# A change to a kernel

A Trainium2 kernel in Tile for eight cores. Each change is traced through the code before it is run; then its result is given, and at the end why.

## The inputs

From the reference program:

~~~python
kernel_name = 'mk_recurrent_d1_jaxref_r4_e6720c'
~~~

The reference program's inputs, by name, type and shape, before any split over the cores:

~~~text
L0_attn_x: bfloat16 [1, 2048, 512]
L0_attn_W_DQ: bfloat16 [128, 512]
L0_attn_W_UQ: bfloat16 [2048, 128]
L0_attn_W_QR: bfloat16 [1024, 128]
L0_attn_W_DKV: bfloat16 [128, 512]
L0_attn_W_UK: bfloat16 [2048, 128]
L0_attn_W_UV: bfloat16 [2048, 128]
L0_attn_W_KR: bfloat16 [64, 512]
L0_attn_W_O: bfloat16 [512, 2048]
L0_ffn_weight: bfloat16 [512, 512]
L0_ffn_lora_A: bfloat16 [8, 16, 512]
L0_ffn_lora_B: bfloat16 [8, 512, 16]
L0_ffn_router_w: bfloat16 [8, 512]
~~~

## The kernel

This version passes the check below.

~~~python
import math
import ml_dtypes
import numpy as np
import concourse.bass as bass
import concourse.tile as tile
from concourse import mybir
BF = mybir.dt.bfloat16
F32 = mybir.dt.float32
ALU = mybir.AluOpType
ACT = mybir.ActivationFunctionType
ENG = mybir.EngineType
GROUP = [list(range(8))]
D = 512
H = 16
NQ = 256
SCALE = 1.0 / math.sqrt(192.0)
CLIP = 80.0
PIECES = ((3, 0), (2, 0), (1, 0), (0, 1), (0, 0))
HI = math.exp(CLIP * SCALE)
LO = math.exp(-CLIP * SCALE)
def input_shard_spec():
    eight = ("core_a", "core_b", "hbm")
    return {
        "L0_attn_W_UQ": (eight, None),
        "L0_attn_W_UK": (eight, None),
        "L0_attn_W_QR": (eight, None),
        "L0_attn_W_UV": (eight, None),
        "L0_attn_W_O": (None, eight),
        "L0_ffn_weight": (eight, None),
    }
def _consts():
    bf = ml_dtypes.bfloat16
    ident = np.eye(128)
    p = np.zeros((64, 64))
    prot = np.zeros((64, 64))
    for j in range(32):
        p[2 * j, j] = 1
        p[2 * j + 1, 32 + j] = 1
        prot[2 * j + 1, j] = -1
        prot[2 * j, 32 + j] = 1
    perm2 = np.zeros((128, 256))
    for b in range(2):
        perm2[64 * b : 64 * b + 64, 64 * b : 64 * b + 64] = p
        perm2[64 * b : 64 * b + 64, 128 + 64 * b : 128 + 64 * b + 64] = prot
    permk = np.zeros((128, 128))
    permk[:64] = np.concatenate([p, prot], axis=1)
    fold = np.tile(np.eye(64), (2, 2))
    cb = np.concatenate([ident, perm2, permk, fold], axis=1).astype(bf)
    inv = 10000.0 ** (-np.arange(0, 64, 2, dtype=np.float32) / 64)
    f = inv[np.arange(128) % 32]
    cfk = np.zeros((8, 128, 256), np.float32)
    cfq = np.zeros((8, 128, 512), np.float32)
    cm = np.zeros((8, 128, 16), np.float32)
    for r in range(8):
        ang = (8 * np.arange(NQ) + r).astype(np.float32)[None, :] * f[:, None]
        cfq[r, :, :256] = np.cos(ang)
        cfq[r, :, 256:] = np.sin(ang)
        ang = (256 * r + np.arange(NQ)).astype(np.float32)[None, :] * f[:64, None]
        cfk[r] = np.concatenate([np.cos(ang), np.sin(ang)], axis=0)
        cm[r] = HI * ((8 * np.arange(16)[None, :] + r) >= np.arange(128)[:, None])
    return cb, cfk, cfq.astype(bf), cm.astype(bf)
def kernel(tc: tile.TileContext, ins: dict, outs: list) -> None:
    nc = tc.nc
    out = outs[0]
    a = {k.replace("L0_", ""): v[:] for k, v in ins.items()}
    cb_np, cfk_np, cfq_np, cm_np = _consts()
    cb_d = nc.inline_tensor(cb_np, name="cbt")
    cfk_d = nc.inline_tensor(cfk_np, name="cfkt")
    cfq_d = nc.inline_tensor(cfq_np, name="cfqt")
    cm_d = nc.inline_tensor(cm_np, name="cmt")
    pid = nc.sync.partition_id()
    with (
        tc.sbuf_pool(name="w", bufs=1) as w,
        tc.sbuf_pool(name="work", bufs=2) as wk,
        tc.psum_pool(name="ps", bufs=2) as ps,
    ):
        wall = w.tile([128, 8, 512], BF, name="wall")
        kc = w.tile([128, 8, NQ], BF, name="kc")
        kr = w.tile([128, 8, NQ], BF, name="kr")
        cn = w.tile([128, 8, NQ], BF, name="cn")
        wfall = w.tile([128, 8, 4, 64], BF, name="wfall")
        bm = w.tile([128, 8, 2, D], BF, name="bm")
        yall = [w.tile([128, 8, 256 if c else 128], BF, name=f"yall{c}{v}") for c, v in PIECES]
        with (
            tc.collective(
                replica_groups=GROUP,
                shared_outs=[t[:] for t in (wall, kc, kr, cn, wfall, bm, *yall)],
                sems=11,
            ) as cc,
            tc.manual_schedule(engines={ENG.PE, ENG.Activation, ENG.DVE, ENG.Pool, ENG.SP}),
        ):
            sems = iter(cc.sems)
            yall = dict(zip(PIECES, yall))
            body(tc, nc, cc, sems, a, out, w, wk, ps, pid,
                 (cb_d, cfk_d, cfq_d, cm_d), (wall, kc, kr, cn, wfall, bm, yall))
def body(tc, nc, cc, sems, a, out, w, wk, ps, pid, consts, shared):
    cb_d, cfk_d, cfq_d, cm_d = consts
    wall, kc, kr, cn, wfall, bm, yall = shared
    def send(dst, src, pattern):
        sem = next(sems)
        inc = cc.remote_dma_broadcast_einops(dst, src, remote_sem=sem, repeat=pattern)
        return lambda: cc.wait_inc(sem, inc, acquire=[dst])
    def load(eng, shape, name, src, dtype=BF):
        t = w.tile(shape, dtype, name=name)
        eng.dma_start(out=t[:], in_=src)
        return t
    def mine(src):
        return src[bass.ds(pid, 1)][0]
    heads = lambda ap: ap.rearrange("(h p) c -> p h c", p=128)
    x = a["attn_x"][0]
    cb = load(nc.scalar, [128, 640], "cb", cb_d[:])
    wdkv = load(nc.sync, [128, D], "wdkv", a["attn_W_DKV"])
    wkr = load(nc.scalar, [64, D], "wkr", a["attn_W_KR"])
    xk = w.tile([128, 2, D], BF, name="xk")
    xkv = x.rearrange("(r b p) d -> r b p d", b=2, r=8)
    for b in range(2):
        nc.sync.dma_start(out=xk[:, b, :], in_=xkv[bass.ds(pid, 1), b][0])
    wuk = load(nc.scalar, [128, 2, 128], "wuk", heads(a["attn_W_UK"]))
    xq = w.tile([128, 2, D], BF, name="xq")
    xqv = x.rearrange("(b p r) d -> r b p d", b=2, r=8)
    nc.sync.dma_start(out=xq[:, 1, :], in_=xqv[bass.ds(pid, 1), 1][0])
    wuq = load(nc.sync, [128, 2, 128], "wuq", heads(a["attn_W_UQ"]))
    wqr = load(nc.sync, [128, 128], "wqr", a["attn_W_QR"])
    cfk = load(nc.sync, [128, 256], "cfk", mine(cfk_d), F32)
    wdq = load(nc.sync, [128, D], "wdq", a["attn_W_DQ"])
    cfq = load(nc.sync, [128, 512], "cfq", mine(cfq_d))
    cm = load(nc.sync, [128, 16], "cm", mine(cm_d))
    nc.scalar.preload_act_table_set("natural_log_exp_and_others")
    ident = cb[:, 0:128]
    perm2 = cb[:, 128:384]
    permk = cb[0:64, 384:512]
    fold = cb[:, 512:640]
    ones = w.tile([128, 128], BF, name="ones")
    nc.gpsimd.memset(ones[:], 1.0)
    eps = w.tile([128, 1], F32, name="eps")
    nc.vector.memset(eps[:], 1e-5)
    def bank(dt=F32, tag="S"):
        return ps.tile([128, 512 if dt == F32 else 1024], dt, tag=tag, name=tag, bufs=dict(S=4, O=2, M=2)[tag])
    def small(dt=F32):
        return bank(dt)
    def misc(dt=F32):
        return bank(dt, "M")
    zero = w.tile([128, 256], BF, name="zero")
    nc.vector.memset(zero[:], 0.0)
    def warm(n):
        t = small()
        for _ in range(n):
            nc.tensor.matmul(t[:, 0:256], zero[:, 0:128], zero[:], start=True, stop=True)
    warm(12)
    flat = lambda t: t.rearrange("p a b -> p (a b)")
    wdkvT = w.tile([128, 4, 128], BF, name="wdkvT")
    t = small(BF)
    for k in range(4):
        nc.tensor.transpose(t[:, 128 * k : 128 * k + 128], wdkv[:, 128 * k : 128 * k + 128], ident)
    nc.scalar.copy(out=flat(wdkvT[:]), in_=t[:, 0:512])
    wkrT = w.tile([128, 4, 128], BF, name="wkrT")
    t = small()
    for k in range(4):
        nc.tensor.matmul(
            t[:, 128 * k : 128 * k + 128], wkr[:, 128 * k : 128 * k + 128], permk, start=True, stop=True
        )
    nc.scalar.copy(out=flat(wkrT[:]), in_=t[:])
    wme = w.tile([128, 512], BF, name="wme")
    twme = small()
    warm(6)
    for u in range(2):
        nc.tensor.matmul(
            twme[:, 128 * u : 128 * u + 128], wuq[:, u, :], wuk[:, u, :], start=True, stop=True
        )
    nc.tensor.matmul(twme[:, 256:512], wqr[:], perm2, start=True, stop=True)
    class Norm:
        def __init__(self, xt, name):
            self.x = xt
            self.st = w.tile([128, 2, 6], F32, name="st" + name)
            self.mv = w.tile([128, 2, 2], F32, name="mv" + name)
            self.rs = w.tile([128, 2], F32, name="rs" + name)
            self.xn = w.tile([128, 2, D], BF, name="xn" + name)
            self.xT = w.tile([128, 4, NQ], BF, name="xT" + name)
        def stats(self, b):
            nc.vector.bn_stats(out=self.st[:, b, :], in_=self.x[:, b, :])
        def aggr(self, *bs):
            for b in bs:
                nc.vector.bn_aggr(out=self.mv[:, b, :], in_=self.st[:, b, :])
        def rstd(self, bs):
            nc.scalar.activation(out=self.rs[:, bs], in_=self.mv[:, bs, 1], func=ACT.Ln, bias=eps[:])
            nc.scalar.activation(out=self.rs[:, bs], in_=self.rs[:, bs], func=ACT.Exp, scale=-0.5)
        def apply(self, *bs):
            for b in bs:
                nc.vector.tensor_scalar(
                    self.xn[:, b, :], self.x[:, b, :], self.mv[:, b, 0:1], self.rs[:, b : b + 1],
                    ALU.subtract, ALU.mult,
                )
        def transpose(self, b, copy, t):
            for k in range(4):
                nc.tensor.transpose(
                    t[:, 128 * k : 128 * k + 128], self.xn[:, b, 128 * k : 128 * k + 128], ident
                )
            copy(
                out=self.xT[:, :, 128 * b : 128 * b + 128],
                in_=t[:, 0:512].rearrange("p (a b) -> p a b", a=4),
            )
    nk, nq = Norm(xk, "k"), Norm(xq, "q")
    nk.stats(0)
    nk.stats(1)
    nk.aggr(0, 1)
    nk.rstd(slice(0, 2))
    nq.stats(1)
    nk.apply(0, 1)
    nq.aggr(1)
    nc.scalar.copy(out=wme[:], in_=twme[:])
    got_w = send(wall[:], wme[:], "R p f -> S p R f")
    warm(5)
    nk.transpose(0, nc.vector.tensor_copy, small(BF))
    nk.transpose(1, nc.scalar.copy, small(BF))
    nq.rstd(slice(1, 2))
    warm(4)
    kc_me = w.tile([128, NQ], BF, name="kc_me")
    kr_me = w.tile([128, NQ], BF, name="kr_me")
    cn_me = w.tile([128, NQ], BF, name="cn_me")
    t = small()
    for k in range(4):
        nc.tensor.matmul(t[:, 0:NQ], wkrT[:, k, :], nk.xT[:, k, :], start=k == 0, stop=k == 3)
    parts = wk.tile([128, NQ], BF, name="parts")
    nc.vector.tensor_tensor(parts[:], t[:, 0:NQ], cfk[:], ALU.mult)
    nq.apply(1)
    t = small()
    for k in range(4):
        nc.tensor.matmul(t[:, 0:NQ], wdkvT[:, k, :], nk.xT[:, k, :], start=k == 0, stop=k == 3)
    nc.scalar.copy(out=kc_me[:], in_=t[:, 0:NQ])
    got_kc = send(kc[:], kc_me[:], "R p f -> S p R f")
    t = small()
    nc.tensor.matmul(t[:, 0:NQ], fold, parts[:], start=True, stop=True)
    nc.scalar.copy(out=kr_me[:], in_=t[:, 0:NQ])
    got_kr = send(kr[:], kr_me[:], "R p f -> S p R f")
    first_late = cc.last_trigger
    t = small(BF)
    for b in range(2):
        nc.tensor.transpose(t[:, 128 * b : 128 * b + 128], kc_me[:, 128 * b : 128 * b + 128], ident)
    nc.scalar.copy(out=cn_me[:], in_=t[:, 0:256])
    got_cn = send(cn[:], cn_me[:], "R p f -> S p R f")
    def follow(dma):
        tc.add_manual_dep(
            dma.ins, first_late.ins.name,
            mybir.DependencyInfo(mybir.DependencyClass.Sync, mybir.DependencyReason.DATA),
            reason="after the keys",
        )
    follow(nc.sync.dma_start(out=xq[:, 0, :], in_=xqv[bass.ds(pid, 1), 0][0]))
    wf = w.tile([64, D], BF, name="wf")
    follow(nc.sync.dma_start(out=wf[:], in_=a["ffn_weight"]))
    la = load(nc.sync, [128, D], "la", a["ffn_lora_A"].rearrange("e r d -> (e r) d"))
    rw = load(nc.sync, [8, D], "rw", a["ffn_router_w"])
    wo = load(nc.sync, [128, 4, 256], "wo", a["attn_W_O"].rearrange("(t p) c -> p t c", p=128))
    wuv = load(nc.sync, [128, 2, 128], "wuv", heads(a["attn_W_UV"]))
    lb = w.tile([128, 4, 8, 16], BF, name="lb")
    for k in range(4):
        nc.sync.dma_start(
            out=lb[:, k],
            in_=a["ffn_lora_B"][:, 128 * k : 128 * k + 128, :].rearrange("e p r -> p e r"),
        )
    xe = w.tile([128, 4, 256], BF, name="xe")
    xev = x.rearrange("(c q r) (h e) -> r h q c e", c=4, r=8, h=2)
    for h in range(2):
        nc.sync.dma_start(out=xe[64 * h : 64 * h + 64], in_=xev[bass.ds(pid, 1), h][0])
    xs = w.tile([128, 2, 128], BF, name="xs")
    xsv = x[0:512].rearrange("(v q r) (h e) -> r h q v e", v=2, r=8, h=4)
    for h in range(4):
        nc.sync.dma_start(out=xs[32 * h : 32 * h + 32], in_=xsv[bass.ds(pid, 1), h][0])
    wdqT = w.tile([128, 4, 128], BF, name="wdqT")
    t = small(BF)
    for k in range(4):
        nc.tensor.transpose(t[:, 128 * k : 128 * k + 128], wdq[:, 128 * k : 128 * k + 128], ident)
    nc.scalar.copy(out=flat(wdqT[:]), in_=t[:, 0:512])
    nq.transpose(1, nc.vector.tensor_copy, small(BF))
    xqT = nq.xT
    cq = w.tile([128, NQ], BF, name="cq")
    def q_latent(b, t):
        for k in range(4):
            nc.tensor.matmul(
                t[:, 0:128], wdqT[:, k, :], xqT[:, k, 128 * b : 128 * b + 128], start=k == 0, stop=k == 3
            )
        nc.vector.tensor_copy(out=cq[:, 128 * b : 128 * b + 128], in_=t[:, 0:128])
    q_latent(1, small())
    got_w()
    qc = w.tile([128, H, NQ], BF, name="qc")
    qr = w.tile([128, 8, NQ], BF, name="qr")
    def q_content(c, g, tile_=misc):
        cols = slice(64 * c, 64 * c + 64)
        t = tile_()
        for u in range(8):
            nc.tensor.matmul(
                t[:, 64 * u : 64 * u + 64], wall[:, u, 128 * g : 128 * g + 128], cq[:, cols],
                start=True, stop=True,
            )
        yield
        (nc.vector.tensor_copy if g else nc.scalar.copy)(
            out=qc[:, 8 * g : 8 * g + 8, cols], in_=t[:].rearrange("p (h q) -> p h q", q=64)
        )
    def q_rope(c, g, tile_=misc):
        cols = slice(64 * c, 64 * c + 64)
        t = tile_()[:].rearrange("p (v u q) -> p v u q", v=2, u=4)
        for v in range(2):
            for u in range(4):
                nc.tensor.matmul(
                    t[:, v, u], wall[:, 4 * g + u, 256 + 128 * v : 384 + 128 * v], cq[:, cols],
                    start=True, stop=True,
                )
        yield
        parts = wk.tile([128, 2, 4, 64], BF, name="qparts")
        for v in range(2):
            nc.vector.tensor_tensor(
                parts[:, v], t[:, v],
                cfq[:, 256 * v + 64 * c : 256 * v + 64 * c + 64].unsqueeze(1).to_broadcast([128, 4, 64]),
                ALU.mult,
            )
        nc.vector.tensor_tensor(qr[:, 4 * g : 4 * g + 4, cols], parts[:, 0], parts[:, 1], ALU.add)
    def q_turn():
        nq.stats(0)
        nq.aggr(0)
        nq.rstd(slice(0, 1))
        yield
        nq.apply(0)
        yield
    def q_late():
        nq.transpose(0, nc.vector.tensor_copy, misc(BF))
        yield
    def q_late2():
        q_latent(0, misc())
        yield
    def run(*tasks):
        for t in tasks:
            next(t)
        for t in tasks:
            next(t, None)
    for g in range(2):
        run(q_content(3, g, small), q_rope(3, g, small))
    state = {}
    def share_ffn():
        wf_me = w.tile([128, 4, 64], BF, name="wf_me")
        t = misc(BF)
        for k in range(4):
            nc.tensor.transpose(
                t[:, 64 * k : 64 * k + 64], wf[:, 128 * k : 128 * k + 128], ident[0:64, 0:64]
            )
        yield
        nc.vector.tensor_copy(out=flat(wf_me[:]), in_=t[:, 0:256])
        state["wf"] = send(wfall[:], wf_me[:], "R p k f -> S p R k f")
    woT = w.tile([128, 2, D], BF, name="woT")
    b_me = w.tile([128, 2, D], BF, name="b_me")
    def turn_wo(u):
        t = misc(BF)
        for k in range(4):
            nc.tensor.transpose(t[:, 128 * k : 128 * k + 128], wo[:, k, 128 * u : 128 * u + 128], ident)
        yield
        nc.vector.tensor_copy(out=woT[:, u, :], in_=t[:, 0:512])
    def absorb_vo(u):
        t = misc()
        nc.tensor.matmul(t[:], wuv[:, u, :], woT[:, u, :], start=True, stop=True)
        yield
        nc.vector.tensor_copy(out=b_me[:, u, :], in_=t[:])
        if u == 1:
            state["bm"] = send(bm[:], b_me[:], "R p v f -> S p R v f")
    laT = w.tile([128, 4, 136], BF, name="laT")
    lbT = w.tile([128, D], BF, name="lbT")
    axT = w.tile([128, 2, 128], BF, name="axT")
    gate = w.tile([128, 4, 256], F32, name="gate")
    def turn_a():
        t = misc(BF)
        for k in range(4):
            nc.tensor.transpose(t[:, 136 * k : 136 * k + 128], la[:, 128 * k : 128 * k + 128], ident)
            nc.tensor.transpose(
                t[:, 136 * k + 128 : 136 * k + 136], rw[:, 128 * k : 128 * k + 128], ident[0:8, 0:8]
            )
        yield
        nc.vector.tensor_copy(out=flat(laT[:]), in_=t[:, 0:544])
    def turn_b():
        t = misc(BF)
        for u in range(4):
            nc.tensor.transpose(
                t[:, 128 * u : 128 * u + 128], lb[:, u].rearrange("p e r -> p (e r)"), ident
            )
        yield
        nc.vector.tensor_copy(out=lbT[:], in_=t[:, 0:512])
    ax = w.tile([128, 2, 8, 16], BF, name="ax")
    def route():
        t = misc()[:, 0:272].rearrange("p (b f) -> p b f", b=2)
        for b in range(2):
            for k in range(4):
                nc.tensor.matmul(
                    t[:, b], xqT[:, k, 128 * b : 128 * b + 128], laT[:, k, :], start=k == 0, stop=k == 3
                )
        yield
        lg = wk.tile([128, 2, 8], F32, name="lg")
        nc.vector.tensor_copy(out=lg[:], in_=t[:, :, 128:136])
        axu = wk.tile([128, 2, 128], F32, name="axu")
        nc.scalar.copy(out=axu[:], in_=t[:, :, 0:128])
        top = wk.tile([128, 2, 8], F32, name="top")
        for b in range(2):
            nc.vector.max(out=top[:, b], in_=lg[:, b])
        dl = wk.tile([128, 2, 8], F32, name="dl")
        nc.vector.tensor_tensor(dl[:], lg[:], top[:, :, 0:1].to_broadcast([128, 2, 8]), ALU.subtract)
        pr = wk.tile([128, 2, 8], F32, name="pr")
        nc.scalar.activation(out=pr[:], in_=dl[:], func=ACT.Exp)
        two = wk.tile([128, 2, 8], F32, name="two")
        nc.vector.memset(two[:, :, 2:8], -3.0e38)
        nc.vector.tensor_copy(out=two[:, :, 0:2], in_=top[:, :, 0:2])
        rest = wk.tile([128, 2, 8], F32, name="rest")
        for b in range(2):
            nc.vector.match_replace(
                out=rest[:, b], in_to_replace=two[:, b], in_values=lg[:, b], imm_value=-3.0e38
            )
        keep = wk.tile([128, 2, 8], F32, name="keep")
        nc.vector.tensor_tensor(keep[:], lg[:], rest[:], ALU.not_equal)
        yield
        wd = wk.tile([128, 2, 8], F32, name="wd")
        nc.vector.tensor_tensor(wd[:], pr[:], keep[:], ALU.mult)
        sm = wk.tile([128, 2], F32, name="sm")
        nc.vector.reduce_sum(out=sm[:], in_=wd[:], axis=mybir.AxisListType.X)
        rc = wk.tile([128, 2], F32, name="rc")
        nc.vector.reciprocal(out=rc[:], in_=sm[:])
        for b in range(2):
            nc.vector.tensor_scalar(wd[:, b], wd[:, b], rc[:, b : b + 1], 2.0, ALU.mult, ALU.mult)
        for b in range(2):
            nc.vector.tensor_tensor(
                ax[:, b], axu[:, b].rearrange("p (e r) -> p e r", e=8),
                wd[:, b].unsqueeze(2).to_broadcast([128, 8, 16]), ALU.mult,
            )
    def route_end():
        t = misc(BF)
        for b in range(2):
            nc.tensor.transpose(
                t[:, 128 * b : 128 * b + 128], ax[:, b].rearrange("p e r -> p (e r)"), ident
            )
        yield
        nc.vector.tensor_copy(out=flat(axT[:]), in_=t[:, 0:256])
    def gate_of(b):
        if b == 1:
            state["wf"]()
        z = misc()
        for u in range(2):
            c = 2 * b + u
            if c:
                groups = [[(slice(64 * c, 64 * c + 64), 256 * u, 256, 64 * h, h) for h in range(2)]]
            else:
                groups = [
                    [(slice(32 * v, 32 * v + 32), 128 * v, 128, 32 * h, h) for h in range(4)] for v in range(2)
                ]
            for parts, k in [(parts, k) for parts in groups for k in range(5)]:
                for q, col, n, p, h in parts:
                    o = z[p : p + q.stop - q.start, col : col + n]
                    if k < 4:
                        rhs = wfall[:, n // 64 * h : n // 64 * h + n // 64, k, :]
                        nc.tensor.matmul(o, xqT[:, k, q], rhs, start=k == 0, stop=False)
                    else:
                        nc.tensor.matmul(
                            o, axT[:, b, q.start - 128 * b : q.stop - 128 * b], lbT[:, n * h : n * h + n],
                            start=False, stop=True,
                        )
        yield
        zs = wk.tile([128, 512], F32, name="zs")
        zc = wk.tile([128, 512], F32, name="zc")
        nc.vector.tensor_copy(out=zs[:], in_=z[:])
        nc.gpsimd.tensor_scalar(zc[:], zs[:], -80.0, None, ALU.max)
        yield
        nc.scalar.activation(out=zc[:], in_=zc[:], func=ACT.Exp, scale=-1.0)
        nc.scalar.activation(out=zc[:], in_=zc[:], func=ACT.Ln, bias=1.0)
        yield
        nc.scalar.activation(out=zc[:], in_=zc[:], func=ACT.Exp, scale=-1.0)
        nc.gpsimd.tensor_tensor(
            gate[:, 2 * b : 2 * b + 2, :], zs[:].rearrange("p (a b) -> p a b", a=2),
            zc[:].rearrange("p (a b) -> p a b", a=2), ALU.mult,
        )
    lo, hi = slice(0, 64), slice(64, 128)
    def blk(tile_, j, rows):
        return tile_[rows, j // 2, 128 * (j % 2) : 128 * (j % 2) + 128]
    def width(c, j):
        return 64 - 16 * max(0, j - 4 * c)
    def scores(pair):
        tiles = []
        for c, j in pair:
            wd = width(c, j)
            q = slice(64 * c + 64 - wd, 64 * c + 64)
            s = [bank(), bank()]
            for g in range(2):
                nc.tensor.matmul(
                    s[g][:, 0 : 8 * wd], blk(kc, j, slice(0, 128)), qc[:, 8 * g : 8 * g + 8, q],
                    start=True, stop=False,
                )
            tiles.append((c, j, wd, q, s))
        for c, j, wd, q, s in tiles:
            for g, rows in enumerate((lo, hi)):
                nc.tensor.matmul(
                    s[g][:, 0 : 8 * wd], blk(kr, j, rows), qr[rows, :, q], start=False, stop=True
                )
        return tiles
    def exps(c, j, wd, q, s, between=None):
        pt = wk.tile([128, 1024], BF, name="pt", bufs=8)
        for g in range(2):
            nc.scalar.activation(
                out=pt[:, 8 * wd * g : 8 * wd * g + 8 * wd], in_=s[g][:, 0 : 8 * wd], func=ACT.Exp, scale=SCALE
            )
            if g == 0 and between:
                between()
        return pt
    def clip(p3, diagonal):
        if diagonal:
            nc.vector.scalar_tensor_tensor(
                out=p3[:, :, 0:16], in0=p3[:, :, 0:16], scalar=LO,
                in1=cm[:].unsqueeze(1).to_broadcast([128, p3.shape[1], 16]), op0=ALU.max, op1=ALU.min,
            )
            p3 = p3[:, :, 16:]
        if p3.shape[2]:
            nc.vector.tensor_scalar(p3, p3, HI, LO, ALU.min, ALU.max)
    def soft(c, j, wd, pt):
        p3 = pt[:, 0 : 16 * wd].rearrange("p (h q) -> p h q", h=H)
        clip(p3, j >= 4 * c)
        odd = j % 2
        key = ("acc", c, odd)
        if j < 2:
            state[key] = p3
        elif j < 4:
            first, state[key] = state[key], wk.tile([128, H, 64], BF, name=f"acc{odd}")
            (nc.gpsimd if odd else nc.vector).tensor_tensor(state[key][:], first, p3, ALU.add)
        else:
            acc = state[key][:, :, 64 - wd :]
            (nc.gpsimd if odd else nc.vector).tensor_tensor(acc, acc, p3, ALU.add)
        return p3
    def half_blocks(v):
        return [[(0, 32), (1, 32)], [(2, 32), (3, 16)]] if v else [[(0, 32), (1, 16)]]
    def half_scores(v):
        banks = []
        for blocks in half_blocks(v):
            pair = [bank(), bank()]
            for j, wd in blocks:
                q = slice(32 * v + 32 - wd, 32 * v + 32)
                for g in range(2):
                    o = pair[g][:, 256 * (j % 2) : 256 * (j % 2) + 8 * wd]
                    nc.tensor.matmul(
                        o, blk(kc, j, slice(0, 128)), qc[:, 8 * g : 8 * g + 8, q],
                        start=(j, wd) == blocks[0], stop=False,
                    )
            banks.append((blocks, pair))
        for blocks, pair in banks:
            for j, wd in blocks:
                q = slice(32 * v + 32 - wd, 32 * v + 32)
                for g, rows in enumerate((lo, hi)):
                    o = pair[g][:, 256 * (j % 2) : 256 * (j % 2) + 8 * wd]
                    nc.tensor.matmul(o, blk(kr, j, rows), qr[rows, :, q], start=False, stop=(j, wd) == blocks[1])
        return banks
    def half_soft(v, banks):
        out_ = []
        for blocks, pair in banks:
            pt = wk.tile([128, 2, 512], BF, name="pth", bufs=4)
            n = 256 + 8 * blocks[1][1]
            for g in range(2):
                nc.scalar.activation(out=pt[:, g, 0:n], in_=pair[g][:, 0:n], func=ACT.Exp, scale=SCALE)
            for j, wd in blocks:
                ps_ = []
                for g in range(2):
                    p3 = pt[:, g, 256 * (j % 2) : 256 * (j % 2) + 8 * wd].rearrange("p (h q) -> p h q", h=8)
                    clip(p3, j >= 2 * v)
                    ps_.append(p3)
                out_.append((j, wd, ps_))
        return out_
    def half_values(v, probs_):
        o = bank(tag="O")[:].rearrange("p (h q) -> p h q", q=32)
        l = misc()[:].rearrange("p (h q) -> p h q", q=32)
        n = len(probs_)
        for dst, sums in ((l, True), (o, False)):
            for g in range(2):
                for i, (j, wd, ps_) in enumerate(probs_):
                    nc.tensor.matmul(
                        dst[:, 8 * g : 8 * g + 8, 32 - wd :], ones[:] if sums else blk(cn, j, slice(0, 128)),
                        ps_[g], start=i == 0, stop=i == n - 1,
                    )
        return o, l
    def half_normalise(v, o, l):
        oT = wk.tile([128, H, 32], BF, name="oTh")
        rl = wk.tile([128, H, 32], F32, name="rlh")
        for f, s in ((ACT.Ln, 1.0), (ACT.Exp, -1.0)):
            for g in range(2):
                hs = slice(8 * g, 8 * g + 8)
                nc.scalar.activation(out=rl[:, hs], in_=(l if f == ACT.Ln else rl)[:, hs], func=f, scale=s)
        for g in range(2):
            hs = slice(8 * g, 8 * g + 8)
            nc.vector.tensor_tensor(oT[:, hs], o[:, hs], rl[:, hs], ALU.mult)
        return oT
    def half_project(v, oT):
        t = misc()
        for u in range(H):
            for h in range(4):
                nc.tensor.matmul(
                    t[32 * h : 32 * h + 32, 0:128], oT[:, u, :],
                    bm[:, u % 8, u // 8, 128 * h : 128 * h + 128], start=u == 0, stop=u == H - 1,
                )
        sg = wk.tile([128, 128], F32, name="sgh")
        nc.vector.tensor_tensor(sg[:], t[:, 0:128], gate[:, 0, 128 * v : 128 * v + 128], ALU.mult)
        y = wk.tile([128, 128], BF, name="yh")
        nc.vector.tensor_tensor(y[:], sg[:], xs[:, v, :], ALU.add)
        ya = yall[0, v]
        send(ya[:], y[:], "R p f -> S p R f")()
        ov = out[0][0:512].rearrange("(v q r) (h e) -> v h q r e", v=2, r=8, h=4)
        for h in range(4):
            (nc.scalar if h % 2 else nc.sync).dma_start(out=ov[v, h], in_=ya[32 * h : 32 * h + 32])
    def values(c, j, p3):
        wd = width(c, j)
        if j == 0:
            state["o", c] = [
                bank(tag="O")[:].rearrange("p (h q) -> p h q", q=64) for _ in range(2)
            ]
        first, last = j == 0, j == 4 * c + 3
        o0, o1 = (o[:, :, 64 - wd :] for o in state["o", c])
        for g, o in enumerate((o0, o1)):
            nc.tensor.matmul(
                o, blk(cn, j, slice(0, 128)), p3[:, 8 * g : 8 * g + 8, :], start=first, stop=last
            )
    def normalise(c, g, tile_=misc):
        l = tile_()
        for odd in range(2):
            acc = state["acc", c, odd][:].rearrange("p h q -> p (h q)")
            nc.tensor.matmul(
                l[:], ones[:], acc[:, 512 * g : 512 * g + 512], start=odd == 0, stop=odd == 1
            )
        yield
        if g == 0:
            state["oT", c] = wk.tile([128, H, 64], BF, name="oT", bufs=4)
        rl = wk.tile([128, 512], F32, name="rl")
        nc.scalar.activation(out=rl[:], in_=l[:], func=ACT.Ln)
        nc.scalar.activation(out=rl[:], in_=rl[:], func=ACT.Exp, scale=-1.0)
        yield
        nc.vector.tensor_tensor(
            state["oT", c][:, 8 * g : 8 * g + 8, :], state["o", c][g],
            rl[:].rearrange("p (h q) -> p h q", q=64), ALU.mult,
        )
    def project(c):
        if c == 3:
            state["bm"]()
        oT = state["oT", c]
        t = misc()
        for u in range(H):
            for h in range(2):
                nc.tensor.matmul(
                    t[64 * h : 64 * h + 64, 0:256], oT[:, u, :],
                    bm[:, u % 8, u // 8, 256 * h : 256 * h + 256], start=u == 0, stop=u == H - 1,
                )
        yield
        sg = wk.tile([128, 256], F32, name="sg")
        nc.vector.tensor_tensor(sg[:], t[:, 0:256], gate[:, c, :], ALU.mult)
        y = wk.tile([128, 256], BF, name="y")
        nc.vector.tensor_tensor(y[:], sg[:], xe[:, c, :], ALU.add)
        send(yall[c, 0][:], y[:], "R p f -> S p R f")()
        ov = out[0].rearrange("(c q r) (h e) -> c h q r e", c=4, r=8, h=2)
        for h in range(2):
            nc.sync.dma_start(out=ov[c, h], in_=yall[c, 0][64 * h : 64 * h + 64])
    got_kc()
    got_kr()
    got_cn()
    order = (3, 2, 1)
    pairs = [((c, j), (c, j + 1)) for c in order for j in range(0, 4 * c + 4, 2)]
    first_of = {c: next(i for i, p in enumerate(pairs) if p[0][0] == c) for c in order}
    n = len(pairs)
    work = [
        q_content(2, 0), q_rope(2, 0), q_content(2, 1), q_rope(2, 1),
        q_turn(), q_late(), q_late2(), share_ffn(),
        turn_wo(0), turn_wo(1), turn_a(), absorb_vo(0),
        absorb_vo(1), turn_b(), route(), None,
        route_end(), normalise(3, 0), normalise(3, 1), q_content(1, 0),
        q_rope(1, 0), gate_of(1), q_content(1, 1), q_rope(1, 1),
        project(3), q_content(0, 0), gate_of(0), q_rope(0, 0),
        None, normalise(2, 0), normalise(2, 1), q_content(0, 1),
        q_rope(0, 1), project(2),
    ]
    open_ = []
    def go_on(keep=None):
        for t in list(open_):
            if t is not keep and next(t, "end") == "end":
                open_.remove(t)
    def start_task(task=None):
        task = task or (work.pop(0) if work else None)
        if task is not None:
            next(task)
            open_.append(task)
    probs, done_v = {}, 0
    def values_until(m):
        nonlocal done_v
        while done_v < m:
            for u, p3 in zip(pairs[done_v], probs.pop(done_v)):
                values(*u, p3)
            done_v += 1
    for b in range(n):
        t0, t1 = scores(pairs[b])
        start_task()
        pt0 = exps(*t0, between=go_on)
        p0 = soft(*t0[:3], pt0)
        pt1 = exps(*t1)
        p1 = soft(*t1[:3], pt1)
        probs[b] = (p0, p1)
        c = pairs[b][0][0]
        values_until(first_of[c] if c != 3 and b < first_of[c] + 2 else b)
        start_task()
        go_on()
    def finish(*tasks):
        for t in tasks:
            for _ in t:
                pass
    assert not work
    finish(*open_)
    s1 = half_scores(1)
    values_until(n)
    ends = [normalise(1, g) for g in range(2)]
    for e in ends:
        next(e)
    p1 = half_soft(1, s1)
    finish(*ends)
    s0 = half_scores(0)
    ol1 = half_values(1, p1)
    p0 = half_soft(0, s0)
    t1 = half_normalise(1, *ol1)
    pr1 = project(1)
    next(pr1)
    ol0 = half_values(0, p0)
    finish(pr1)
    t0 = half_normalise(0, *ol0)
    half_project(1, t1)
    half_project(0, t0)
~~~

## The check

Each version is built for the chip and then run in the instruction-level simulator with its race detector on. The run must end, and the outputs must be finite and agree with the reference within bounds. A version can fail by a data race, a semaphore race, a deadlock, NaN or inf, wrong values, a read of memory that it has not written, or a refusal by the build. The simulator fills memory that was never written with NaN and refuses most reads of bytes that still belong to an earlier tile. Tile gives a tile its slot at its first write; tiles of one tag take their slots in the order in which the code first writes them, while other ready work may be reordered; a deadlock over slots is found when the kernel is built.

## Change 1, to the kernel above

~~~diff
--- before.py
+++ after.py
@@ -109,18 +109,18 @@
     heads = lambda ap: ap.rearrange("(h p) c -> p h c", p=128)
     x = a["attn_x"][0]
     cb = load(nc.scalar, [128, 640], "cb", cb_d[:])
-    wdkv = load(nc.sync, [128, D], "wdkv", a["attn_W_DKV"])
-    wkr = load(nc.scalar, [64, D], "wkr", a["attn_W_KR"])
+    wkr = load(nc.sync, [64, D], "wkr", a["attn_W_KR"])
+    wuq = load(nc.scalar, [128, 2, 128], "wuq", heads(a["attn_W_UQ"]))
+    wuk = load(nc.scalar, [128, 2, 128], "wuk", heads(a["attn_W_UK"]))
+    wqr = load(nc.scalar, [128, 128], "wqr", a["attn_W_QR"])
     xk = w.tile([128, 2, D], BF, name="xk")
     xkv = x.rearrange("(r b p) d -> r b p d", b=2, r=8)
     for b in range(2):
         nc.sync.dma_start(out=xk[:, b, :], in_=xkv[bass.ds(pid, 1), b][0])
-    wuk = load(nc.scalar, [128, 2, 128], "wuk", heads(a["attn_W_UK"]))
     xq = w.tile([128, 2, D], BF, name="xq")
     xqv = x.rearrange("(b p r) d -> r b p d", b=2, r=8)
     nc.sync.dma_start(out=xq[:, 1, :], in_=xqv[bass.ds(pid, 1), 1][0])
-    wuq = load(nc.sync, [128, 2, 128], "wuq", heads(a["attn_W_UQ"]))
-    wqr = load(nc.sync, [128, 128], "wqr", a["attn_W_QR"])
+    wdkv = load(nc.sync, [128, D], "wdkv", a["attn_W_DKV"])
     cfk = load(nc.sync, [128, 256], "cfk", mine(cfk_d), F32)
     wdq = load(nc.sync, [128, D], "wdq", a["attn_W_DQ"])
     cfq = load(nc.sync, [128, 512], "cfq", mine(cfq_d))
@@ -148,11 +148,6 @@
             nc.tensor.matmul(t[:, 0:256], zero[:, 0:128], zero[:], start=True, stop=True)
     warm(12)
     flat = lambda t: t.rearrange("p a b -> p (a b)")
-    wdkvT = w.tile([128, 4, 128], BF, name="wdkvT")
-    t = small(BF)
-    for k in range(4):
-        nc.tensor.transpose(t[:, 128 * k : 128 * k + 128], wdkv[:, 128 * k : 128 * k + 128], ident)
-    nc.scalar.copy(out=flat(wdkvT[:]), in_=t[:, 0:512])
     wkrT = w.tile([128, 4, 128], BF, name="wkrT")
     t = small()
     for k in range(4):
@@ -162,12 +157,18 @@
     nc.scalar.copy(out=flat(wkrT[:]), in_=t[:])
     wme = w.tile([128, 512], BF, name="wme")
     twme = small()
-    warm(6)
     for u in range(2):
         nc.tensor.matmul(
             twme[:, 128 * u : 128 * u + 128], wuq[:, u, :], wuk[:, u, :], start=True, stop=True
         )
     nc.tensor.matmul(twme[:, 256:512], wqr[:], perm2, start=True, stop=True)
+    nc.scalar.copy(out=wme[:], in_=twme[:])
+    got_w = send(wall[:], wme[:], "R p f -> S p R f")
+    warm(6)
+    wdkvT = w.tile([128, 4, 128], BF, name="wdkvT")
+    tdkv = small(BF)
+    for k in range(4):
+        nc.tensor.transpose(tdkv[:, 128 * k : 128 * k + 128], wdkv[:, 128 * k : 128 * k + 128], ident)
     class Norm:
         def __init__(self, xt, name):
             self.x = xt
@@ -207,13 +208,12 @@
     nq.stats(1)
     nk.apply(0, 1)
     nq.aggr(1)
-    nc.scalar.copy(out=wme[:], in_=twme[:])
-    got_w = send(wall[:], wme[:], "R p f -> S p R f")
-    warm(5)
+    warm(3)
     nk.transpose(0, nc.vector.tensor_copy, small(BF))
     nk.transpose(1, nc.scalar.copy, small(BF))
+    nc.scalar.copy(out=flat(wdkvT[:]), in_=tdkv[:, 0:512])
     nq.rstd(slice(1, 2))
-    warm(4)
+    warm(3)
     kc_me = w.tile([128, NQ], BF, name="kc_me")
     kr_me = w.tile([128, NQ], BF, name="kr_me")
     cn_me = w.tile([128, NQ], BF, name="cn_me")
@@ -292,7 +292,7 @@
                 start=True, stop=True,
             )
         yield
-        (nc.vector.tensor_copy if g else nc.scalar.copy)(
+        (nc.vector.tensor_copy if g and c < 3 else nc.scalar.copy)(
             out=qc[:, 8 * g : 8 * g + 8, cols], in_=t[:].rearrange("p (h q) -> p h q", q=64)
         )
     def q_rope(c, g, tile_=misc):
@@ -613,23 +613,29 @@
             nc.tensor.matmul(
                 o, blk(cn, j, slice(0, 128)), p3[:, 8 * g : 8 * g + 8, :], start=first, stop=last
             )
-    def normalise(c, g, tile_=misc):
-        l = tile_()
-        for odd in range(2):
-            acc = state["acc", c, odd][:].rearrange("p h q -> p (h q)")
-            nc.tensor.matmul(
-                l[:], ones[:], acc[:, 512 * g : 512 * g + 512], start=odd == 0, stop=odd == 1
-            )
-        yield
+    def release(c):
+        osb = state["osb", c] = wk.tile([128, H, 64], F32, name="osb")
+        for g in range(2):
+            nc.vector.tensor_copy(out=osb[:, 8 * g : 8 * g + 8, :], in_=state["o", c][g])
+    def normalise(c, g):
         if g == 0:
+            acc = state["acc", c, 0]
+            nc.vector.tensor_tensor(acc[:], acc[:], state["acc", c, 1][:], ALU.add)
             state["oT", c] = wk.tile([128, H, 64], BF, name="oT", bufs=4)
+        hs = slice(8 * g, 8 * g + 8)
+        l = misc()
+        nc.tensor.matmul(
+            l[:], ones[:], state["acc", c, 0][:, hs].rearrange("p h q -> p (h q)"), start=True, stop=True
+        )
+        yield
         rl = wk.tile([128, 512], F32, name="rl")
         nc.scalar.activation(out=rl[:], in_=l[:], func=ACT.Ln)
+        yield
         nc.scalar.activation(out=rl[:], in_=rl[:], func=ACT.Exp, scale=-1.0)
         yield
+        src = state["osb", c][:, hs] if ("osb", c) in state else state["o", c][g]
         nc.vector.tensor_tensor(
-            state["oT", c][:, 8 * g : 8 * g + 8, :], state["o", c][g],
-            rl[:].rearrange("p (h q) -> p h q", q=64), ALU.mult,
+            state["oT", c][:, hs], src, rl[:].rearrange("p (h q) -> p h q", q=64), ALU.mult
         )
     def project(c):
         if c == 3:
@@ -663,11 +669,11 @@
         q_turn(), q_late(), q_late2(), share_ffn(),
         turn_wo(0), turn_wo(1), turn_a(), absorb_vo(0),
         absorb_vo(1), turn_b(), route(), None,
-        route_end(), normalise(3, 0), normalise(3, 1), q_content(1, 0),
-        q_rope(1, 0), gate_of(1), q_content(1, 1), q_rope(1, 1),
-        project(3), q_content(0, 0), gate_of(0), q_rope(0, 0),
-        None, normalise(2, 0), normalise(2, 1), q_content(0, 1),
-        q_rope(0, 1), project(2),
+        route_end(), q_content(1, 0), q_rope(1, 0), normalise(3, 0),
+        gate_of(1), q_content(1, 1), normalise(3, 1), q_rope(1, 1),
+        q_content(0, 0), project(3), gate_of(0), q_rope(0, 0),
+        q_content(0, 1), None, q_rope(0, 1), normalise(2, 0),
+        None, normalise(2, 1), None, project(2),
     ]
     open_ = []
     def go_on(keep=None):
@@ -683,9 +689,12 @@
     def values_until(m):
         nonlocal done_v
         while done_v < m:
+            c, j = pairs[done_v][0]
             for u, p3 in zip(pairs[done_v], probs.pop(done_v)):
                 values(*u, p3)
             done_v += 1
+            if j == 4 * c + 2 and c > 1:
+                release(c)
     for b in range(n):
         t0, t1 = scores(pairs[b])
         start_task()
@@ -695,7 +704,7 @@
         p1 = soft(*t1[:3], pt1)
         probs[b] = (p0, p1)
         c = pairs[b][0][0]
-        values_until(first_of[c] if c != 3 and b < first_of[c] + 2 else b)
+        values_until(first_of[c] if c != 3 and b == first_of[c] else b)
         start_task()
         go_on()
     def finish(*tasks):
~~~

### Trace

1. The diff, hunk by hunk:
 - Loads: `wkr`, `wuq`, `wuk`, `wqr` and `wdkv` change queue or position. Shapes are kept.
 - Prologue: the `wdkv` transposes move after the `wall` send, into S-tag tile `tdkv`. Its copy to `wdkvT` moves after `nk.transpose(1, ...)`.
 - The `wme` copy and its `send` move earlier, and warm counts change.
 - `q_content`: the copy engine becomes ScalarE for c < 3.
 - New `release(c)`: wk tile `osb`, [128,16,64] F32, which copies the O banks out.
 - `normalise`: acc0 += acc1 on VectorE, one matmul into M, one more `yield`, source `osb`.
 - `work`: reordered, with 36 entries.
 - `values_until`: calls `release` for c > 1, and the lag at a new c is one iteration.

2. Loads. Each of the five names is still bound before its first read: `wkr` before `wkrT`, `wuq`, `wuk`, `wqr` before `twme`, and `wdkv` before `tdkv`. `wdkv` now stands after `xk` and `xq[:, 1, :]` on the sync queue. Neither of those DMAs needs PE, so no loop of waits forms.

3. S tag, four slots, in order of first write: warm(12) s0, the `wkrT` tile s1, `twme` s2, warm(6) s3, then `tdkv`, warm(3), transpose 0, transpose 1, warm(3). Can transpose 0 wait for ever on `twme`? Its reader `nc.scalar.copy(out=wme[:], in_=twme[:])` now stands before all `nk` work and needs only earlier matmuls. The reader of `tdkv` is the ScalarE copy just after transpose 1's copy, and that waits only on earlier PE work. `wdkvT` is written by that copy before the `kc_me` matmuls read it. There is no cycle.

4. Semaphores. `send` takes `next(sems)` in the order w, kc, kr, cn, wf, bm, then five pieces, 11 in all against `sems=11`. Moving the first send leaves it first.

5. Space. `osb` adds 4096 B × 2 = 8 KiB per partition. The printed w tiles come to about 118 kB. The wk tiles come to about 69 kB before `osb` and 77 kB after. About 195 kB stands against roughly 208 KiB, which the Trainium skill's SBUF page gives as usable on trn2, so the growth fits with more than 5 KiB spare.

6. Operands. `release` reads PSUM as VectorE's only tensor input and writes F32 to SBUF, which is legal. `acc[:] + acc1` has both inputs in SBUF at partition 0, so their start quadrants are equal. ScalarE reading PSUM in `q_content` is legal too.

7. O banks. `pairs`: c=3 is indices 0..7, c=2 is 8..13, c=1 is 14..17; n=18. At b=8 `values_until(8)` finishes pair 7 (j=14 = 4·3+2) and `release(3)` follows. At b=9 pair 8 writes new O tiles and waits on the two VectorE copies already issued. At b=14 pair 13 (j=10) triggers `release(2)`, and at b=15 pair 14 takes the banks. c=1 has no `osb`, so it reads `state["o", c][g]`, and `finish(*ends)` precedes `half_values`. This closes.

8. `acc`. The soft adds of c=3 end at b=7 and `normalise(3, 0)` starts at b=9. c=2 ends at b=13 and `normalise(2, 0)` starts at b=15. The in-place add is therefore after all its producers. acc slots: c=1 reuses c=3's at b=15, after the `normalise(3, 1)` matmul at b=11.

9. Work indices. Each b pops entry 2b (A) before `exps`, then runs `go_on` once through `between` in `exps(*t0, between=go_on)`; `exps(*t1)` has none. It then pops 2b+1 (B) and calls `go_on` again. 36 pops empty the list, so `assert not work` holds. A started M tile is read by the very next `go_on` at the latest, so two M slots suffice.

10. `normalise` now has three yields, so a task needs its start plus three `go_on` calls before the `tensor_tensor` into `state["oT", c]` is issued. Does every `project` start after that?
 - `normalise(3, 0)` is entry 19, b=9 B: Ln at b=9 end, Exp at b=10 middle, the write at b=10 end.
 - `normalise(3, 1)` is entry 22, b=11 A: Ln at b=11 middle, Exp at b=11 end, the write at b=12 middle. `project(3)` is entry 25, b=12 B, and follows the write. `gate_of(1)`, entry 20, ends at b=11 middle, so `gate` is ready also.

11. The same for c=2.
 - `normalise(2, 0)` is entry 31, b=15 B: the write of heads 0..7 comes at b=16 end.
 - `normalise(2, 1)` is entry 33, b=16 B: Ln at b=16 end, Exp at b=17 middle, and the third `yield` stops it there.
 - `project(2)` is entry 35, b=17 B. The closing lines are `start_task()` and then `go_on()`. `start_task` runs `next(task)`, which issues all 16 heads' matmuls with `oT[:, u, :]`, u = 0..15.
 - Only the `go_on()` after it resumes `normalise(2, 1)` and issues the write of `state["oT", c][:, hs]` for heads 8..15.

12. Can a dependency repair this? Tile derives RAW from accesses already traced. When the `project(2)` matmuls are traced, heads 8..15 of that tile have no writer. The later write becomes a write after a read and is held behind the matmuls. On every schedule PE reads heads 8..15 of the c=2 `oT` tile before they are written. The slot (one of four) holds either never-written bytes or leftovers from c=3's `oT`.

13. The tail. `half_scores` reads `qc` and `qr` columns 0..63, written by entries 24, 27, 28 and 30, all completed by b=15. Nothing else is found there.

14. Weighing. The prologue, banks, semaphores and space close. The added `yield` makes `normalise(2, 1)` one `go_on` too long for its place two entries before `project(2)`. The forecast is a certain read of unwritten `oT` bytes by the c=2 projection. Should it be reported only through its contents, it would appear as NaN, but the fault met first is the read itself.

Verdict before the run: it reads memory that it has not written, or goes out of bounds (chance of passing: 4 in 100).

### Result

The version read memory that it had not written, or went out of bounds.

~~~text
concourse.bass_interp.WorkerFailure: Worker process crashed during simulation: 1 (exit code 1), 2 (exit code 1), 3 (exit code 1), 4 (exit code 1), 5 (exit code 1), 6 (exit code 1), 7 (exit code 1), 8 (exit code 1)
Worker 1 raised RuntimeError: Attempt to read data for sbuf tensor oT_1182 (id: 137) accessed memory that's uninitialized
(The other workers' errors are in this exception's `raised`, and on stderr.)
~~~

## Trying a fix

Step 11 already found this fault: `oT_1182` in the message is an `oT` tile, and the unwritten bytes are heads 8..15 of c=2, read by `project(2)`. `normalise(2, 1)` must start one `go_on` earlier, at entry 32, so that its write is traced at the middle of b=17.

~~~diff
--- before.py
+++ after.py
@@ -674,5 +674,5 @@
         q_content(0, 0), project(3), gate_of(0), q_rope(0, 0),
         q_content(0, 1), None, q_rope(0, 1), normalise(2, 0),
-        None, normalise(2, 1), None, project(2),
+        normalise(2, 1), None, None, project(2),
     ]
     open_ = []
~~~

`normalise(2, 1)` now starts at b=16 A: Ln at b=16 middle, Exp at b=16 end, write at b=17 middle, before `project(2)` at b=17 B. The list keeps 36 entries. The M tile of `normalise(2, 0)` is read at b=15 end, and two `rl` tiles fit two slots. No space is added. The remaining risk is a fault in the tail, or in values, that the crash hid. Chance of passing: 88 in 100.

The patched version passed the check.

The run confirms that the changed start lets the simulated run pass; the patched version was not run on a chip. The patch cures the fault and gives up nothing of the change: the three yields, `release` and the in-place add stay, and a `None` only changes place. "must start one `go_on` earlier" is too strong: removing the added `yield` between Ln and Exp would also put the write before `project(2)`, but would undo that line.

## Why change 1 failed

The deciding rule is Tile's: it derives dependencies from the accesses already traced, so a read waits only for a writer traced before it. Before the change, `normalise` wrote at its second resume, and `normalise(2, 1)` started three entries before `project(2)`, which left room for it.

A chip would be harmed too: the c=2 projection would multiply whatever bytes the slot held (not run).

The trace in hindsight. Step 11 decided it, with step 10's count of three `go_on` calls; both recount correctly, as does step 12's reasoning that the late write becomes a write after a read. Step 1 reads one hunk the wrong way round: `g and c < 3` leaves VectorE for g = 1 at c < 3, and only `q_content(3, 1)` moves to ScalarE. Nothing later turns on it, since ScalarE may read PSUM either way, as step 6 says. Step 5 mixes units: its 118 kB for w recounts to 117,748 bytes (115.0 KiB), but its 69 and 77 for wk are KiB, for 70,176 and 78,368 bytes. The total is 196,116 bytes (191.5 KiB), so its conclusion holds. Step 12 left open "never-written bytes or leftovers"; the message says uninitialized. No second fault was named. The patched version keeps the three yields, and also `release` and the in-place add that steps 5 to 8 cleared, and it passed in the simulator.

To carry over. When a `yield` is added to a generator task in a hand-ordered work list, or an entry is moved, recount for every consumer entry how many resumes the producer has had when the consumer's segment that reads the data is issued, the last pair in the list included. Here `project` reads `oT` in its first segment.
